# A change to a kernel

A Trainium2 kernel in raw Bass. Each change is traced through the code before it is run; then its result is given, and at the end why.

## The inputs

From the reference program:

~~~python
kernel_name = 'mk_gnn_preln_d2_gnn_r32_1899d2'
~~~

The reference program's inputs, by name, type and shape:

~~~text
x: float32 [3125, 64]
src: int32 [103125]
dst: int32 [103125]
edge_weight: float32 [103125]
L0_gnn_W0: float32 [64, 64]
L0_gnn_b0: float32 [64]
L0_gnn_W1: float32 [64, 64]
L0_gnn_b1: float32 [64]
L1_gnn_W1: float32 [128, 128]
L1_gnn_b1: float32 [128]
L1_gnn_W2: float32 [128, 64]
L1_gnn_b2: float32 [64]
~~~

## The kernel

This version passes the check below. Parts that the changes do not touch are left out, as marked.

~~~python
import concourse.bass as bass
from concourse import mybir
from contextlib import ExitStack
N = 3125
F = 64
HID = 128
E = 103125
PN = 125
NB = N // PN
TE = 128
GT = 16
GE = GT * TE
NG = -(-E // GE)
PAIRS = (NG - 1) // 2
AHEAD = 2
TILES = (NG + AHEAD) * GT
LAST = -(-(E - (NG - 1) * GE) // TE)
# ... lines 18 to 32 stand in the diff
    f32, bf16, i32 = mybir.dt.float32, mybir.dt.bfloat16, mybir.dt.int32
# ... lines 34 to 37 left out
    with ctx:
        def sb(name, shape, dt=f32):
            return ctx.enter_context(nc.sbuf_tensor(name, shape, dt))
        def sem(name):
            return ctx.enter_context(nc.semaphore(name))
# ... lines 43 to 60 stand in the diff
        w0_sb = sb("w0_sb", [F, F])
# ... lines 62 to 72 left out
        before = sb("before", [128, 128], bf16)
# ... lines 74 to 83 stand in the diff
        tabi = sb("tabi", [1, NG + AHEAD], i32)
        flag = sb("flag", [128, 6])
# ... lines 86 to 91 left out
        idx = [sb(f"idx{k}", [128, GT], i32) for k in range(2)]
# ... lines 93 to 98 stand in the diff
        def carve(words, dt=f32, parts=128):
            at[0] += words
            assert at[0] <= ARENA, at[0]
            view = arena[0:parts, at[0] - words:at[0]]
            return view if dt == f32 else view.bitcast(dt)
        BK = [carve(GT * NB // 2, bf16).rearrange("p (t b) -> p t b", b=NB) for _ in range(2)]
        BP = carve(GT * NB).rearrange("p (t b) -> p t b", b=NB)
        S1 = [carve(GT * NS // 2, bf16).rearrange("p (s t) -> p s t", t=GT) for _ in range(2)]
# ... lines 107 to 109 left out
        OD = carve(NB * W // 2, bf16).rearrange("p (w b) -> p w b", b=NB)
        WD = [[carve(NB * W // 2, bf16).rearrange("p (w b) -> p w b", b=NB) for _ in range(3)]
# ... lines 112 to 128 stand in the diff
        srcI = arena[:, TILES:2 * TILES].bitcast(i32)
        u = [arena[:, i * TILES:(i + 1) * TILES] for i in range(2, 6)]
        ui = arena[:, 6 * TILES:7 * TILES].bitcast(i32)
        PS = ctx.enter_context(nc.psum_tensor("PS", [128, 4096], f32))
        MU = PS[0:PN, 0:NB * F].rearrange("p (b f) -> p b f", b=NB)
        def bank(n):
            return PS[:, 512 * n:512 * n + 512]
# ... lines 136 to 146 stand in the diff
        consts_set = sem("consts_set")
        vec = sem("vec")
        asked, answered = sem("asked"), sem("answered")
        act = sem("act")
        base_ps, table_set = sem("base_ps"), sem("table_set")
        ranks_set, ranks_ps, ranks_checked = sem("ranks_set"), sem("ranks_ps"), sem("ranks_checked")
# ... lines 153 to 159 left out
        p_stored, q3_set, q_stored = sem("p_stored"), sem("q3_set"), sem("q_stored")
# ... lines 161 to 165 left out
        def counts(name, n=1):
            made = [sem(f"{name}{i}") for i in range(n)]
            loop_sems.extend(made)
            return made if n > 1 else made[0]
        def nth(i):
            return i + 1 + PRIMED
        primed = sem("primed")
        bucket_set, field_set, prefix_done, picked, rank_set, slot1_set, slots_done, slots_set = (
# ... lines 174 to 180 left out
        a_stored = sem("a_stored")
        a_in = [sem(f"a_in{k}") for k in range(2)]
        applied2, added2, counted, cdloc_set, cone_set = (counts(n) for n in (
            "applied2", "added2", "counted", "cdloc_set", "cone_set"))
        gathered = [sem(f"gathered{k}") for k in range(2)]
# ... lines 186 to 195 stand in the diff
            [counts(f"{n}{i}_") for i in range(3)] for n in (
                "any_rows", "any_dloc", "any_onehot", "any_sum", "any_added", "any_qidx"))
        qf_stored, any_cleared = sem("qf_stored"), sem("any_cleared")
        block = ctx.enter_context(nc.Block())
        def groups(eng, body):
            body(0, 0, 0)
# ... lines 202 to 207 stand in the diff
            eng.wait_ge(table_set if stage == 0 else ranks_checked, 1)
            return eng.value_load(oki[0:1, stage:stage + 1], min_val=0, max_val=1)
        @block.sync
        def _(sp):
# ... lines 212 to 214 left out
            sp.dma_start(yb[:, 0, :], b0.partition_broadcast(128)).then_inc(weights_in, 16)
            sp.dma_start(yb[:, 1, :], b1.partition_broadcast(128)).then_inc(weights_in, 16)
            sp.dma_start(b2b[:, :], eb2.partition_broadcast(128)).then_inc(weights_in, 16)
            sp.dma_start(w0_sb[:, :], w0T[:, :]).then_inc(weights_in, 16)
            sp.dma_start(w1_sb[:, :], w1T[:, :]).then_inc(weights_in, 16)
            sp.dma_start(W1a[:, :], W1[0:F, :]).then_inc(weights_in, 16)
# ... lines 221 to 234 stand in the diff
                             a_d[bass.ds(g, 1), :, :].rearrange("g p w -> (g p) w")).then_inc(a_in[k], 16)
            def any_indices(i):
                with sp.Fori(0, NG) as g:
                    sp.wait_ge(any_rows[i], nth(g - 1))
                    sp.dma_start(idx[0][:, :], src_t[:, bass.ds(g * GT, GT)]).then_inc(any_idx[i], 16)
            def store_table(l):
                sp.wait_ge(xt_set, l + 1)
# ... lines 242 to 247 stand in the diff
                with sp.If(fast == 0):
                    store_table(l)
                    any_indices(l)
                if l == 1:
                    with sp.If(fast == 1):
                        sp.wait_ge(xt_set, 2)
                        groups(sp, load_blocks)
            sp.wait_ge(p_set, 1)
# ... lines 256 to 285 stand in the diff
            sp.wait_ge(p_stored, 16)
            sp.wait_ge(q_tail, 16)
        @block.gpsimd
        def _(pool):
            pool.memset(ones[:, :], 1.0).then_inc(consts_set, 1)
            pool.memset(ident[:, :], 0.0).then_inc(consts_set, 1)
            pool.iota(rampi[:, :], [[1, 128]], base=0, channel_multiplier=0).then_inc(consts_set, 1)
            pool.iota(colpi[:, :], [[0, 1]], base=0, channel_multiplier=1).then_inc(consts_set, 1)
# ... lines 294 to 300 stand in the diff
                               base=-1, pattern=[[1, 128]], channel_multiplier=-1).then_inc(consts_set, 1)
            for s in loop_sems:
                pool.sem_inc(s, PRIMED)
            pool.sem_inc(primed, 1)
# ... lines 305 to 312 left out
            def any_gather(i, table, dest):
                with pool.Fori(0, NG) as g:
# ... lines 315 to 321 left out
                    if i == 2:
                        pool.wait_ge(any_qidx[i], nth(g))
                        pool.sem_inc(begun, 1)
                        for t in range(GT):
# ... lines 326 to 334 stand in the diff
                                            bass.IndirectOffsetOnAxis(ap=idx[k][:, t:t + 1], axis=0))\
                        .then_inc(gathered[k], 16)
# ... lines 337 to 346 left out
            pool.wait_ge(p_stored, 16)
            with pool.If(fast == 0):
# ... lines 349 to 355 stand in the diff
        LOG_FUNCS = [ACT.Sqrt, ACT.Sqrt, ACT.Ln]
        @block.scalar
        def _(sc):
# ... lines 359 to 368 left out
            def copy_ht():
                sc.wait_ge(ht_ps, 1)
                for c in range(0, NB, 4):
                    n = min(4, NB - c)
                    ps = PS[0:F, 128 * c:128 * c + 500][:, 0:PN * n].rearrange("f (b p) -> f b p", b=n)
                    last = nc.scalar.activation(HT[0:F, c:c + n, :], ps, ACT.Copy)
                return last
# ... lines 376 to 382 stand in the diff
                sc.wait_ge(applied, nth(g - 2))
                for c, bs in enumerate(CHUNKS):
# ... lines 385 to 393 stand in the diff
            for l in range(2):
                sc.wait_ge(mu_ps, l + 1)
# ... lines 396 to 399 left out
                if l == 0:
# ... lines 401 to 406 stand in the diff
                nc.scalar.activation(HT[0:F, :, :], aggT[0:F, 0:N].rearrange("f (p b) -> f b p", b=NB),
                                     ACT.Relu).then_inc(ht_set, 1)
# ... lines 409 to 413 left out
            for c in range(0, NB, 4):
                n = min(4, NB - c)
                ps = PS[0:F, 128 * c:128 * c + 500][:, 0:PN * n].rearrange("f (b p) -> f b p", b=n)
                last = nc.scalar.activation(HT[0:F, c:c + n, :], ps, ACT.Copy)
            last.then_inc(ht_set, 1)
            sc.wait_ge(p_ps, 1)
# ... lines 420 to 427 stand in the diff
                n = min(4, NB - c)
                ps = PS[:, 128 * c:128 * c + 500][:, 0:PN * n].rearrange("f (b p) -> f b p", b=n)
# ... lines 430 to 443 stand in the diff
            n_ask = [0]
            n_square = [0]
            def link(ins):
                n_vec[0] += 1
                ins.then_inc(vec, 1)
                ve.wait_ge(vec, n_vec[0])
# ... lines 450 to 463 left out
            def tt(o, i, j, op):
                link(ve.tensor_tensor(o, i, j, op))
            def ts(o, i, c1, op1, c2=None, op2=ALU.bypass):
                link(ve.tensor_scalar(o, i, c1, c2, op1, op2))
# ... lines 468 to 556 left out
                ve.tensor_tensor(A[:, :, :], A[:, :, :], wide(row(S)), ALU.mult).then_inc(xt_set, 1)
# ... lines 558 to 570 stand in the diff
            link(ve.tensor_copy(u[1], ui))
            link(ve.scalar_tensor_tensor(u[0], u[1], -float(NB), u[0], ALU.mult, ALU.add))
            ts(u[2], u[0], 0.0, ALU.is_lt)
            ts(u[3], u[0], float(NB), ALU.is_ge)
            tt(u[3], u[3], u[2], ALU.subtract)
            tt(u[1], u[1], u[3], ALU.add)
# ... lines 577 to 583 stand in the diff
               basef[:, :].unsqueeze(2).broadcast_to([128, NG + AHEAD, GT]), ALU.subtract)
            ve.tensor_copy(fieldT[:, :, 0], u[1])
# ... lines 586 to 592 left out
            ve.tensor_reduce(flag[:, 0:1], u[3], X, ALU.add).then_inc(norm_in, 1)
            ve.wait_ge(base_ps, 2)
            link(ve.tensor_scalar(flag[:, 1:2], PS[:, 3072:3073], float(E), None, ALU.is_equal))
            link(ve.tensor_copy(oki[0:1, 0:1], flag[0:1, 1:2]))
            link(ve.memset(rmax[:, :], 0.0))
            ve.tensor_copy(tabi[0:1, :], basef[0:1, :]).then_inc(table_set, 1)
            ve.wait_ge(x_in, 16)
            layer_norm(A[:, :, :], x_sb[:, :, :])
            ve.wait_ge(vec, n_vec[0])
            ve.sem_inc(norm_in, 1)
# ... lines 603 to 624 left out
            def rank_edges(g, k):
# ... lines 626 to 631 left out
                nc.vector.tensor_reduce(rankf[k][:, :], BP, X, ALU.add).then_inc(rank_set, 1)
                ve.wait_ge(rank_set, nth(g))
                ve.wait_ge(slots_done, nth(g - 2))
# ... lines 635 to 641 stand in the diff
                ve.wait_ge(slots_set, nth(g))
                ve.wait_ge(blocks_done[-1], nth(g - 2))
                nc.vector.tensor_tensor(OD, row_of[:, 1:1 + W, :],
                                        slots[k][:, 1, :].unsqueeze(1).broadcast_to([128, W, NB]),
                                        ALU.is_equal).then_inc(dst1_set, 1)
# ... lines 647 to 655 left out
            def add_sums(g):
                base = window(ve, g)
                ve.wait_ge(applied, nth(g))
                ve.wait_ge(added, nth(g - 1))
                win = aggT[0:F, bass.ds(base, W)]
# ... lines 661 to 679 left out
            def second_layer():
                def body(g, k, n):
# ... lines 682 to 689 left out
                    base = window(ve, g)
                    ve.wait_ge(applied2, nth(g))
                    ve.wait_ge(added2, 2 * g + PRIMED)
                    win = aggT[0:F, bass.ds(base, W)]
# ... lines 694 to 788 left out
            ve.sem_inc(norm_in, 1)
            link(ve.tensor_copy(row(Z), PS[0:PN, 3584:3584 + NB]))
            ts(row(Z), row(Z), 1.0, ALU.add, 1.0, ALU.max)
            link(ve.reciprocal(row(Z), row(Z)))
# ... lines 793 to 843 stand in the diff
            ve.wait_ge(fin_ps, 2)
            tt(A[:, :, :], MU, wide(row(Z)), ALU.mult)
            ve.tensor_tensor(A[:, :, :], A[:, :, :], x_sb[:, :, :], ALU.add).then_inc(fin_set, 1)
        @block.tensor
        def _(pe):
            mm = nc.tensor.matmul
# ... lines 850 to 856 left out
            def product(weights):
                for b in range(NB):
# ... lines 859 to 865 stand in the diff
            pe.wait_ge(norm_in, 1)
            mm(PS[:, 3072:3073], ones[:, :], flag[:, 0:1], start=True, stop=True).then_inc(base_ps, 1)
# ... lines 868 to 888 left out
            def blocks(g, k):
                pe.wait_ge(onehots_set, nth(g))
                for c, bs in enumerate(CHUNKS):
                    pe.wait_ge(blocks_set[c], nth(g - 1))
                    for i, b in enumerate(bs):
                        for part in range(3):
# ... lines 895 to 900 stand in the diff
                last.then_inc(done, 1)
            k_apply = [0]
            def first_body(g, k, n):
# ... lines 904 to 909 stand in the diff
# ... lines 910 to 931 left out
            for l in range(2):
                if l == 0:
                    fast = in_order(pe, 0)
                    with pe.If(fast == 1):
# ... lines 936 to 941 stand in the diff
                    mm(PS[:, 3072:3073], ones[:, :], flag[:, 3:4], start=True, stop=True).then_inc(ranks_ps, 1)
# ... lines 943 to 973 left out
            for c in range(0, NB, 4):
                n = min(4, NB - c)
                o = PS[:, 128 * c:128 * c + PN * n]
                mm(o, W1a[:, :], HT[0:F, c:c + n, :].rearrange("f b p -> f (b p)"), start=True, stop=False)
# ... lines 978 to 1008 stand in the diff
            for b in range(NB):
                last = mm(MU[:, b, :], RT[:, 0:N].rearrange("f (p b) -> f b p", b=NB)[:, b, :], W2_sb[:, :],
                          start=True, stop=True)
            last.then_inc(fin_ps, 1)
def kernel(**inputs):
# ... lines 1014 to 1019 left out
    dst_row, dst_t = tiles(inputs["dst"], -1)
# ... lines 1021 to 1038 left out
~~~

## The check

Each version is built for the chip and then run in the instruction-level simulator with its race detector on. The run must end, and the outputs must be finite and agree with the reference within bounds. A version can fail by a data race, a semaphore race, a deadlock, NaN or inf, wrong values, a read of memory that it has not written, or a refusal by the build. The simulator fills memory that was never written with NaN and refuses most reads of bytes that still belong to an earlier tile.

## Change 1, to the kernel above

~~~diff
--- before.py
+++ after.py
@@ -18,15 +18,18 @@
 NS = 128
 FIELDS = 5
 CB = 7
+ROUNDS = 7
+assert NG == 7 * ROUNDS + 2
 CHUNKS = [range(b, min(b + CB, NB)) for b in range(0, NB, CB)]
 W = 72
 NV = -(-N // W)
 NW = N + W
 PRIMED = 2
+QUADS = [range(b, min(b + 4, NB)) for b in range(0, NB, 4)]
 MIN_NORM = 1e-15
 MAXNORM = 1.0 - 0.004
 CLIP = 1.0 - 1e-07
-ARENA = 25200
+ARENA = 30600
 ARTANH = [1.0 / k for k in (13, 11, 9, 7, 5, 3)]
 SMALL = 0.3
 def gnn_kernel(nc, x, src_t, dst_t, w_t, dst_row, w0T, b0, w1T, b1, W1, eb1, W2, eb2, out):
@@ -43,18 +46,21 @@
         xt_d = nc.dram_tensor("xt_table", (N, F), f32, kind="Internal").ap()
         p_d = nc.dram_tensor("p_table", (N, HID), f32, kind="Internal").ap()
         qf_d = nc.dram_tensor("q_full", (N, HID), f32, kind="Internal").ap()
+        off_d = nc.dram_tensor("offset_rows", (NG, GE), bf16, kind="Internal").ap()
+        slot_d = nc.dram_tensor("slot_rows", (NG + AHEAD, 2 * NB * NS), bf16, kind="Internal").ap()
         a_d = nc.dram_tensor("adjacency", (NG, PN, NB * W), f32, kind="Internal").ap()
         q_d = nc.dram_tensor("q_table", (NW, 3 * HID), bf16, kind="Internal").ap()
         dstT = sb("dstT", [128, TILES])
         wT = sb("wT", [128, TILES])
         offT = sb("offT", [128, TILES])
-        fieldT = sb("fieldT", [128, TILES, FIELDS], bf16)
-        bktT = sb("bktT", [128, TILES], bf16)
         x_sb = sb("x_sb", [PN, NB, F])
         A = sb("A", [PN, NB, F])
-        B = sb("B", [PN, NB, F])
-        C = sb("C", [PN, NB, F])
-        HT = sb("HT", [F + 1, NB, PN])
+        Bw = sb("Bw", [128, NB * F])
+        Cw = sb("Cw", [128, NB * F])
+        HTw = sb("HTw", [128, NB * 128])
+        B = Bw[0:PN, :].rearrange("p (b f) -> p b f", b=NB)
+        C = Cw[0:PN, :].rearrange("p (b f) -> p b f", b=NB)
+        HT = HTw[0:F + 1, 0:NB * PN].rearrange("f (b p) -> f b p", b=NB)
         aggT = sb("aggT", [F + 1, NW])
         RT = sb("RT", [HID, NW])
         SQ = RT[0:F, 0:N].rearrange("f (b p) -> f b p", b=NB)
@@ -74,10 +80,10 @@
         rampi = sb("rampi", [128, 128], i32)
         ramp = sb("ramp", [128, 128])
         rampb = sb("rampb", [128, 128], bf16)
-        row_of = sb("row_of", [128, 128, NB], bf16)
-        slot_of = sb("slot_of", [128, NS, GT], bf16)
+        identb = sb("identb", [128, 128], bf16)
         colpi = sb("colpi", [128, 1], i32)
         colp = sb("colp", [128, 1])
+        colp1 = sb("colp1", [128, 1])
         vtabi = sb("vtabi", [128, NV], i32)
         vtab = sb("vtab", [128, NV])
         basef = sb("basef", [128, NG + AHEAD])
@@ -93,6 +99,8 @@
         dloc = [sb(f"dloc{k}", [128, GT]) for k in range(2)]
         rank = [sb(f"rank{k}", [128, GT], bf16) for k in range(2)]
         rankf = [sb(f"rankf{k}", [128, GT]) for k in range(2)]
+        slot_dst = sb("slot_dst", [128, NG + AHEAD, NB], bf16)
+        slot_row = [sb(f"slot_row{k}", [2 * NB, NS], bf16) for k in range(2)]
         slots = [sb(f"slots{k}", [128, FIELDS, NB], bf16) for k in range(2)]
         arena = sb("arena", [128, ARENA])
         at = [0]
@@ -112,17 +120,37 @@
               for _ in range(2)]
         AB = [carve(NB * W).rearrange("p (b w) -> p b w", w=W) for _ in range(2)]
         OC = [carve(GT * W // 2, bf16).rearrange("p (t w) -> p t w", w=W) for _ in range(2)]
+        fieldT = carve(TILES * FIELDS // 2, bf16).rearrange("p (t f) -> p t f", f=FIELDS)
+        bktT = carve(TILES // 2, bf16)
+        row_of = carve(NB * 64, bf16).rearrange("p (n b) -> p n b", b=NB)
+        slot_of = carve(NS * GT // 2, bf16).rearrange("p (s t) -> p s t", t=GT)
         at[0] = 0
-        PQ = carve(NB * HID, parts=PN).rearrange("p (b h) -> p b h", h=HID)
-        Q3 = carve(NB * 3 * HID // 2, bf16, PN).rearrange("p (b c h) -> p b c h", c=3, h=HID)
+        PQ = carve(NB * HID)[0:PN].rearrange("p (b h) -> p b h", h=HID)
+        P3 = carve(NB * 3 * HID // 2, bf16, PN).rearrange("p (b c h) -> p b c h", c=3, h=HID)
         GP = [carve(GT * HID).rearrange("p (t h) -> p t h", h=HID) for _ in range(2)]
+        early = at[0]
         H = [carve(GT * HID).rearrange("p (t h) -> p t h", h=HID) for _ in range(2)]
         O = [carve(GT * W).rearrange("p (t w) -> p t w", w=W) for _ in range(2)]
-        dbc = [carve(GE, i32, W) for _ in range(2)]
+        dbc = [carve(GE // 2, bf16, W) for _ in range(2)]
         OT = [carve(GE // 2, bf16, W) for _ in range(2)]
         qw = [carve(3 * HID // 2, bf16, W).rearrange("p (c h) -> p c h", h=HID) for _ in range(2)]
-        cloc = [carve(1, parts=W) for _ in range(2)]
-        RQ = arena[0:PN, NB * HID + NB * 3 * HID // 2:][:, 0:NB * HID].rearrange("p (b h) -> p b h", h=HID)
+        qs = [carve(3 * HID // 2, bf16, W).rearrange("p (c h) -> p c h", h=HID) for _ in range(2)]
+        OTs = [carve(NB * NS // 2, bf16, PN).rearrange("p (b s) -> p b s", s=NS) for _ in range(2)]
+        Os = [carve(NB * W).rearrange("p (b w) -> p b w", w=W) for _ in range(2)]
+        end = at[0]
+        OTd = [HTw[0:W, k * NB * NS // 2:(k + 1) * NB * NS // 2].bitcast(bf16).rearrange("p (b s) -> p b s", s=NS)
+               for k in range(2)]
+        src_bc, dst_bc = Bw[0:PN, :].bitcast(bf16), Cw[0:W, :].bitcast(bf16)
+        Hs = arena[:, 0:NB * HID].rearrange("p (b h) -> p b h", h=HID)
+        at[0] = early
+        Q3 = carve(NB * 3 * HID // 2, bf16, PN).rearrange("p (b c h) -> p b c h", c=3, h=HID)
+        assert at[0] <= early + 2 * GT * (HID + W)
+        at[0] = early + 2 * GT * (HID + W)
+        RQ = carve(NB * HID, parts=PN).rearrange("p (b h) -> p b h", h=HID)
+        at[0] = end - 2 * NB * W - NB * NS
+        QF = carve(NB * HID, parts=PN).rearrange("p (b h) -> p b h", h=HID)
+        row_i = arena[0:NG, 7 * TILES:7 * TILES + GE].bitcast(i32)
+        row_b = arena[0:NG, 7 * TILES + GE:7 * TILES + 3 * GE // 2].bitcast(bf16)
         G = GP[0][:, 0:GT // 2, :].rearrange("p t (a f) -> p (t a) f", a=2)
         M = H[0].rearrange("p t h -> p (t h)")[:, 0:GT * (F + 1)].rearrange("p (t f) -> p t f", t=GT)
         dstI = arena[:, 0:TILES].bitcast(i32)
@@ -136,11 +164,13 @@
         prefix_ps = bank(0)[:, 0:GT * NB].rearrange("p (t b) -> p t b", b=NB)
         slots_ps = bank(1)[:, 0:FIELDS * NB].rearrange("p (f b) -> p f b", b=NB)
         agg_ps = bank(2)[0:F, 0:W]
+        row_t_ps = bank(3)[0:2 * NB, 0:NS]
         cnt_ps = bank(3)[F:F + 1, 0:W]
         blocks_ps = [bank(4 + c)[:, 0:len(bs) * W].rearrange("p (b w) -> p b w", w=W)
                      for c, bs in enumerate(CHUNKS)]
         any_ps = bank(6)[:, 0:W]
-        r_ps = [bank(6 + k)[:, 0:W] for k in range(2)]
+        r_ps, rs_ps = bank(6)[:, 0:W], bank(7)[:, 0:W]
+        ts_ps = [bank(4 + i).rearrange("p (b h) -> p b h", h=HID) for i in range(2)]
         t_ps = [PS[:, 1024 * k:1024 * k + 1024].rearrange("p (t h) -> p t h", h=HID) for k in range(2)]
         row_ps = [PS[0:PN, 2048 + 512 * k:2048 + 512 * k + NB] for k in range(2)]
         edges_in, x_in, weights_in = sem("edges_in"), sem("x_in"), sem("weights_in")
@@ -186,10 +216,15 @@
         idx_in = [sem(f"idx_in{k}") for k in range(2)]
         dst_in = [sem(f"dst_in{k}") for k in range(2)]
         qwin_in = [sem(f"qwin_in{k}") for k in range(2)]
-        dloc_set, onehot_set, cloc_set, onehotT_set, t_done, t_added, relu_set, sum_done, sum_added = (
-            counts(n) for n in (
-                "dloc_set", "onehot_set", "cloc_set", "onehotT_set", "t_done", "t_added", "relu_set",
-                "sum_done", "sum_added"))
+        dloc_set, onehot_set, onehotT_set, t_done, t_added, relu_set, sum_done, rt_added = (
+            counts(n) for n in ("dloc_set", "onehot_set", "onehotT_set", "t_done", "t_added", "relu_set",
+                                "sum_done", "rt_added"))
+        slots_in = sem("slots_in")
+        src_onehot_set, s_onehots_set, s_t_done, s_relu_set, s_sum_done = (counts(n) for n in (
+            "src_onehot_set", "s_onehots_set", "s_t_done", "s_relu_set", "s_sum_done"))
+        row_done, row_set, row_saved = (counts(n) for n in ("row_done", "row_set", "row_saved"))
+        row_stored, off_in, off_set, off_stored, p3_set = (sem(n) for n in (
+            "row_stored", "off_in", "off_set", "off_stored", "p3_set"))
         any_idx, any_gathered, any_gathered_q = ([sem(f"{n}{i}") for i in range(3)] for n in (
             "any_idx", "any_gathered", "any_gathered_q"))
         any_rows, any_dloc, any_onehot, any_sum, any_added, any_qidx = (
@@ -202,6 +237,29 @@
             with eng.Fori(0, PAIRS) as j:
                 body(2 * j + 1, 1, j)
                 body(2 * j + 2, 0, j + 1)
+        def f_group(j, c):
+            return 7 * j + 2 * c
+        def s_group(j, c):
+            return 7 * j + 2 * c + 1
+        def f_added(j, c):
+            return 7 * j + (1, 3, 5, 6)[c]
+        def s_added(j, c):
+            return 7 * j + 2 * c
+        def back(j, c):
+            return (j, c - 1) if c else (j - 1, 3)
+        def ahead(j, c):
+            return (j, c + 1) if c < 3 else (j + 1, 0)
+        S_BUFFER = (0, 1, 0)
+        S_LAG = (1, 3, 2)
+        def s_ahead(j, c):
+            return {0: (j, 1), 1: (j, 2), 3: (j + 1, 0)}.get(c)
+        def rounds(eng, step):
+            for c in range(4):
+                step(0, c, c == 0, False)
+            with eng.Fori(1, ROUNDS) as j:
+                for c in range(4):
+                    step(j, c, False, False)
+            step(ROUNDS, 0, False, True)
         def window(eng, group):
             return eng.value_load(tabi[0:1, bass.ds(group, 1)], min_val=0, max_val=N - 1)
         def in_order(eng, stage):
@@ -221,14 +279,25 @@
             sp.dma_start(W1b[0:F, :], W1[F:2 * F, :]).then_inc(weights_in, 16)
             sp.dma_start(W1b[F:F + 1, :], eb1.partition_broadcast(1)).then_inc(weights_in, 16)
             sp.dma_start(W2_sb[:, :], W2[:, :]).then_inc(weights_in, 16)
-            sp.wait_ge(consts_set, 11)
+            sp.dma_start(row_i, dst_row[0:NG * GE].rearrange("(g e) -> g e", e=GE)).then_inc(off_in, 16)
+            sp.wait_ge(off_set, 1)
+            sp.dma_start(off_d[:, :], row_b).then_inc(off_stored, 16)
+            sp.wait_ge(consts_set, 13)
             sp.dma_start(q_d[N:NW, :], ZQ[:, :]).then_inc(q_tail, 16)
             def store_blocks(g, k, n):
                 sp.wait_ge(blocks_set[-1], nth(g))
                 sp.dma_start(a_d[bass.ds(g, 1), :, :].rearrange("g p w -> (g p) w"),
                              AB[k][0:PN].rearrange("p b w -> p (b w)")).then_inc(a_stored, 16)
+                store_rows(g + 1, 1 - k)
                 sp.wait_ge(a_stored, 16 * (g + 1))
                 sp.sem_inc(saved, 1)
+                sp.wait_ge(row_stored, 16 * (g + 2))
+                sp.sem_inc(row_saved, 1)
+            def store_rows(g, k):
+                sp.wait_ge(row_set, nth(g))
+                last = slot_d[bass.ds(g, 1), :]
+                sp.dma_start(last.rearrange("g (b s) -> (g b) s", s=NS), slot_row[k][:, :])\
+                    .then_inc(row_stored, 16)
             def load_blocks(g, k, n):
                 sp.wait_ge(applied2, nth(g - 2))
                 sp.dma_start(AB[k][0:PN].rearrange("p b w -> p (b w)"),
@@ -242,6 +311,10 @@
                 sp.dma_start(xt_d.rearrange("(p b) f -> p b f", b=NB), A[:, :, :]).then_inc(xt_stored, 16)
             fast = in_order(sp, 0)
             with sp.If(fast == 1):
+                sp.wait_ge(off_stored, 16)
+                store_rows(0, 0)
+                sp.wait_ge(row_stored, 16)
+                sp.sem_inc(row_saved, 1)
                 groups(sp, store_blocks)
             fast = in_order(sp, 1)
             for l in range(2):
@@ -256,30 +329,44 @@
             sp.dma_start(p_d.rearrange("(p b) f -> p b f", b=NB), PQ).then_inc(p_stored, 16)
             with sp.If(fast == 0):
                 sp.wait_ge(q_set, 1)
-                sp.dma_start(qf_d.rearrange("(p b) f -> p b f", b=NB), PQ).then_inc(qf_stored, 16)
+                sp.dma_start(qf_d.rearrange("(p b) f -> p b f", b=NB), QF).then_inc(qf_stored, 16)
                 any_indices(2)
                 sp.wait_ge(qf_stored, 16)
-            def load_windows(g, k):
-                sp.wait_ge(relu_set, nth(2 * (g - 2) + 1))
+            def load_edges(j, c):
+                i, k, g = 4 * j + c, c % 2, f_group(j, c)
+                sp.wait_ge(relu_set, nth(2 * (i - 2) + 1))
                 sp.dma_start(idx[k][:, :], src_t[:, bass.ds(g * GT, GT)]).then_inc(idx_in[k], 16)
                 base = window(sp, g)
-                sp.wait_ge(onehotT_set, nth(g - 2))
-                sp.dma_start(dbc[k], dst_row[bass.ds(g * GE, GE)].partition_broadcast(W)).then_inc(dst_in[k], 16)
-                sp.wait_ge(t_done, nth(2 * (g - 2) + 1))
+                sp.wait_ge(onehotT_set, nth(i - 2))
+                sp.dma_start(dbc[k], off_d[bass.ds(g, 1), :].rearrange("g e -> (g e)").partition_broadcast(W))\
+                    .then_inc(dst_in[k], 16)
+                sp.wait_ge(t_done, nth(2 * (i - 2) + 1))
                 sp.dma_start(qw[k].rearrange("p c h -> p (c h)"), q_d[bass.ds(base, W), :])\
                     .then_inc(qwin_in[k], 16)
+            def load_slots(j, c):
+                m, g = 3 * j + c, s_group(j, c)
+                row = slot_d[bass.ds(g, 1), :].rearrange("g s -> (g s)")
+                base = window(sp, g)
+                sp.wait_ge(s_onehots_set, nth(m - 1))
+                sp.dma_start(src_bc, row[0:NB * NS].partition_broadcast(PN)).then_inc(slots_in, 16)
+                sp.dma_start(dst_bc, row[NB * NS:2 * NB * NS].partition_broadcast(W)).then_inc(slots_in, 16)
+                sp.wait_ge(s_sum_done, nth(m - S_LAG[c]))
+                sp.dma_start(qs[S_BUFFER[c]].rearrange("p c h -> p (c h)"), q_d[bass.ds(base, W), :])\
+                    .then_inc(slots_in, 16)
+            def load_step(j, c, first, last):
+                if not last:
+                    if s_ahead(j, c):
+                        load_slots(*s_ahead(j, c))
+                    load_edges(*ahead(j, c))
             with sp.If(fast == 1):
                 sp.wait_ge(q3_set, 1)
                 sp.dma_start(q_d[0:N, :].rearrange("(p b) f -> p (b f)", b=NB),
                              Q3.rearrange("p b c f -> p (b c f)")).then_inc(q_stored, 16)
                 sp.wait_ge(q_stored, 16)
                 sp.wait_ge(q_tail, 16)
-                load_windows(0, 0)
-                load_windows(1, 1)
-                groups(sp, lambda g, k, n: load_windows(g + AHEAD, k))
-                for k in range(2):
-                    for s, uses in ((idx_in, 1), (dst_in, 1), (qwin_in, 1)):
-                        sp.wait_ge(s[k], 16 * (PAIRS + 2 - k))
+                load_slots(0, 0)
+                load_edges(0, 0)
+                rounds(sp, load_step)
             sp.wait_ge(fin_set, 1)
             sp.dma_start(out.rearrange("(p b) f -> p b f", b=NB), A[:, :, :]).then_inc(out_stored, 16)
             sp.wait_ge(out_stored, 16)
@@ -294,7 +381,10 @@
             pool.iota(vtabi[:, :], [[W, NV]], base=0, channel_multiplier=0).then_inc(consts_set, 1)
             pool.memset(onesb[:, :], 1.0).then_inc(consts_set, 1)
             pool.memset(before[:, :], 1.0).then_inc(consts_set, 1)
-            pool.wait_ge(consts_set, 9)
+            pool.memset(identb[:, :], 0.0).then_inc(consts_set, 1)
+            pool.wait_ge(consts_set, 10)
+            pool.affine_select(out=identb[:, :], in_=identb[:, :], compare_op=ALU.not_equal, fill=1.0,
+                               base=0, pattern=[[-1, 128]], channel_multiplier=1).then_inc(consts_set, 1)
             pool.affine_select(out=ident[:, :], in_=ident[:, :], compare_op=ALU.not_equal, fill=1.0,
                                base=0, pattern=[[-1, 128]], channel_multiplier=1).then_inc(consts_set, 1)
             pool.affine_select(out=before[:, :], in_=before[:, :], compare_op=ALU.is_ge, fill=0.0,
@@ -326,9 +416,10 @@
                             pool.indirect_dma_start(GP[1][:, t, :], None, qf_d[:, :],
                                                     bass.IndirectOffsetOnAxis(ap=idx[1][:, t:t + 1], axis=0))\
                                 .then_inc(any_gathered_q[i], 16)
-            def gather(g, k, n):
-                pool.wait_ge(idx_in[k], 16 * (n + 1))
-                pool.wait_ge(relu_set, nth(2 * (g - 2) + 1))
+            def gather(j, c, first, last):
+                i, k = 4 * j + c, c % 2
+                pool.wait_ge(idx_in[k], 8 * (i - k) + 16)
+                pool.wait_ge(relu_set, nth(2 * (i - 2) + 1))
                 pool.sem_inc(begun, 1)
                 for t in range(GT):
                     pool.indirect_dma_start(GP[k][:, t, :], None, p_d[:, :],
@@ -349,7 +440,7 @@
                 pool.wait_ge(qf_stored, 16)
                 any_gather(2, p_d, GP[0])
             with pool.If(fast == 1):
-                groups(pool, gather)
+                rounds(pool, gather)
         Y_FUNCS = [ACT.Sqrt, ACT.Tanh, ACT.Sqrt]
         EXP_FUNCS = [ACT.Sqrt, ACT.Tanh, ACT.Sqrt]
         LINEAR_FUNCS = [ACT.Sqrt, ACT.Ln, ACT.Sqrt, ACT.Tanh, ACT.Sqrt]
@@ -376,7 +467,12 @@
             def take_slots(g, k):
                 sc.wait_ge(slots_done, nth(g))
                 sc.wait_ge(onehots_set, nth(g - 2))
+                nc.scalar.activation(slot_dst[:, bass.ds(g, 1), :], slots_ps[:, 1:2, :], ACT.Copy)
                 nc.scalar.activation(slots[k][:, :, :], slots_ps, ACT.Copy).then_inc(slots_set, 1)
+            def take_rows(g, k):
+                sc.wait_ge(row_done, nth(g))
+                sc.wait_ge(row_saved, nth(g - 2))
+                nc.scalar.activation(slot_row[k][:, :], row_t_ps, ACT.Copy).then_inc(row_set, 1)
             def evict(g, k, n):
                 take_slots(g + 1, 1 - k)
                 sc.wait_ge(saved, nth(g - 2))
@@ -385,9 +481,10 @@
                     sc.wait_ge(blocks_done[c], nth(g))
                     nc.scalar.activation(AB[k][:, bs[0]:bs[-1] + 1, :], blocks_ps[c], ACT.Copy)\
                         .then_inc(blocks_set[c], 1)
+                take_rows(g + 1, 1 - k)
             answer([ACT.Sqrt])
             sc.wait_ge(primed, 1)
-            sc.wait_ge(consts_set, 11)
+            sc.wait_ge(consts_set, 13)
             copy_ht().then_inc(ht_set, 1)
             answer(Y_FUNCS)
             answer(EXP_FUNCS)
@@ -401,6 +498,7 @@
                     fast = in_order(sc, 0)
                     with sc.If(fast == 1):
                         take_slots(0, 0)
+                        take_rows(0, 0)
                         groups(sc, evict)
                     fast = in_order(sc, 1)
                 sc.wait_ge(sq_set, 2 * l + 1)
@@ -420,8 +518,7 @@
             nc.scalar.activation(PQ, PS[0:PN, 0:NB * HID].rearrange("p (b h) -> p b h", b=NB),
                                  ACT.Copy).then_inc(p_set, 1)
             sc.wait_ge(q_ps, 1)
-            sc.wait_ge(p_stored, 16)
-            nc.scalar.activation(PQ, PS[0:PN, 0:NB * HID].rearrange("p (b h) -> p b h", b=NB),
+            nc.scalar.activation(QF, PS[0:PN, 0:NB * HID].rearrange("p (b h) -> p b h", b=NB),
                                  ACT.Copy).then_inc(q_set, 1)
             sc.wait_ge(self_ps, 1)
             for c in range(0, NB, 4):
@@ -430,14 +527,30 @@
                 last = nc.scalar.activation(RT[:, 0:N].rearrange("f (p b) -> f b p", b=NB)[:, c:c + n, :],
                                             ps, ACT.Relu)
             last.then_inc(self_set, 1)
-            def relu_messages(g, k, n):
-                sc.wait_ge(sum_done, nth(g - 2))
+            def relu_gathered(j, c):
+                i, k = 4 * j + c, c % 2
+                sc.wait_ge(sum_done, nth(i - 2))
                 for half in range(2):
-                    sc.wait_ge(t_added, nth(2 * g + half))
+                    sc.wait_ge(t_added, nth(2 * i + half))
                     part = slice(8 * half, 8 * half + 8)
                     nc.scalar.activation(H[k][:, part, :], GP[k][:, part, :], ACT.Relu).then_inc(relu_set, 1)
+            def relu_slots(j, c):
+                m = 3 * j + c
+                sc.wait_ge(s_sum_done, nth(m - 1))
+                for q, bs in enumerate(QUADS):
+                    sc.wait_ge(s_t_done, nth(len(QUADS) * m + q))
+                    nc.scalar.activation(Hs[:, bs[0]:bs[-1] + 1, :], ts_ps[q % 2][:, 0:len(bs), :], ACT.Relu)\
+                        .then_inc(s_relu_set, 1)
+            def relu_step(j, c, first, last):
+                if not first:
+                    relu_gathered(*back(j, c))
+                if c < 3:
+                    relu_slots(j, c)
             with sc.If(fast == 1):
-                groups(sc, relu_messages)
+                sc.wait_ge(q_stored, 16)
+                sc.wait_ge(p3_set, 1)
+                rounds(sc, relu_step)
+                relu_gathered(ROUNDS, 0)
         @block.vector
         def _(ve):
             n_vec = [0]
@@ -558,13 +671,14 @@
             ve.memset(HT[F:F + 1, :, :], 1.0).then_inc(consts_set, 1)
             ve.memset(ZQ[:, :], 0.0).then_inc(consts_set, 1)
             ve.wait_ge(edges_in, 48)
-            ve.wait_ge(consts_set, 11)
+            ve.wait_ge(consts_set, 13)
             link(ve.tensor_copy(dstT[:, :], dstI))
             ve.tensor_copy(ramp[:, :], rampi[:, :])
             link(ve.tensor_copy(rampb[:, :], rampi[:, :]))
-            ve.tensor_copy(row_of[:, :, :], rampb[:, :].unsqueeze(2).broadcast_to([128, 128, NB]))
-            ve.tensor_copy(slot_of[:, :, :], rampb[:, 0:NS].unsqueeze(2).broadcast_to([128, NS, GT]))
+            ve.tensor_copy(row_of, rampb[:, :].unsqueeze(2).broadcast_to([128, 128, NB]))
+            ve.tensor_copy(slot_of, rampb[:, 0:NS].unsqueeze(2).broadcast_to([128, NS, GT]))
             ve.tensor_copy(colp[:, :], colpi[:, :])
+            ve.tensor_scalar(colp1[:, :], colpi[:, :], 1.0, None, ALU.add)
             link(ve.tensor_copy(vtab[:, :], vtabi[:, :]))
             link(ve.tensor_copy(u[0], srcI))
             ts(ui, u[0], 1.0 / NB, ALU.mult)
@@ -577,7 +691,11 @@
             link(ve.scalar_tensor_tensor(u[0], u[3], -float(NB), u[0], ALU.mult, ALU.add))
             ts(u[2], dstT[:, :], 0.0, ALU.is_ge)
             link(ve.scalar_tensor_tensor(u[0], u[0], 1.0, u[2], ALU.add, ALU.mult))
-            ts(bktT[:, :], u[0], -1.0, ALU.add)
+            ts(bktT, u[0], -1.0, ALU.add)
+            ve.wait_ge(off_in, 16)
+            ts(flag[0:NG, 5:6], row_i[:, 0:1], 0.0, ALU.max)
+            ve.tensor_scalar(row_b, row_i, flag[0:NG, 5:6], None, ALU.subtract).then_inc(off_set, 1)
+            ve.wait_ge(off_set, 1)
             ve.wait_ge(base_ps, 1)
             link(ve.tensor_scalar(basef[:, :], PS[:, 3584:3584 + NG + AHEAD], 0.0, None, ALU.max))
             tt(offT[:, :].rearrange("p (g t) -> p g t", t=GT), dstT[:, :].rearrange("p (g t) -> p g t", t=GT),
@@ -635,7 +753,7 @@
                 nc.vector.tensor_copy(rank[k][:, :], rankf[k][:, :]).then_inc(rankb_set, 1)
                 nc.vector.tensor_tensor(rmax[:, :], rmax[:, :], rankf[k][:, :], ALU.max)
                 ve.wait_ge(rankb_set, nth(g))
-                nc.vector.tensor_tensor(S1[k], slot_of[:, :, :],
+                nc.vector.tensor_tensor(S1[k], slot_of,
                                         rank[k][:, :].unsqueeze(1).broadcast_to([128, NS, GT]),
                                         ALU.is_equal).then_inc(slot1_set, 1)
             def slot_onehots(g, k):
@@ -793,51 +911,80 @@
             tt(x_sb[:, :, :], x_sb[:, :, :], b2b[P_, :].unsqueeze(1).broadcast_to([PN, NB, F]), ALU.add)
             link(ve.memset(RT[:, N:NW], 0.0))
             ve.wait_ge(q_set, 1)
-            link(ve.tensor_copy(Q3[:, :, 0, :], PQ))
-            tt(RQ, PQ, Q3[:, :, 0, :], ALU.subtract)
+            link(ve.tensor_copy(Q3[:, :, 0, :], QF))
+            tt(RQ, QF, Q3[:, :, 0, :], ALU.subtract)
             link(ve.tensor_copy(Q3[:, :, 1, :], RQ))
             tt(RQ, RQ, Q3[:, :, 1, :], ALU.subtract)
             ve.tensor_copy(Q3[:, :, 2, :], RQ).then_inc(q3_set, 1)
             ve.wait_ge(q3_set, 1)
+            ve.wait_ge(p_stored, 16)
+            link(ve.tensor_copy(P3[:, :, 0, :], PQ))
+            tt(PQ, PQ, P3[:, :, 0, :], ALU.subtract)
+            link(ve.tensor_copy(P3[:, :, 1, :], PQ))
+            tt(PQ, PQ, P3[:, :, 1, :], ALU.subtract)
+            ve.tensor_copy(P3[:, :, 2, :], PQ).then_inc(p3_set, 1)
+            ve.wait_ge(p3_set, 1)
             ve.wait_ge(self_set, 1)
-            def destinations(g, k, n):
-                ve.wait_ge(onehot_set, nth(g - 2))
+            def destinations(j, c):
+                i, k, g = 4 * j + c, c % 2, f_group(j, c)
+                ve.wait_ge(onehot_set, nth(i - 2))
                 nc.vector.tensor_copy(dloc[k][:, :], offT[:, bass.ds(g * GT, GT)]).then_inc(dloc_set, 1)
-                ve.wait_ge(onehotT_set, nth(g - 2))
-                nc.vector.tensor_scalar(cloc[k], colp[0:W, :], basef[0:W, bass.ds(g, 1)], None,
-                                        ALU.add).then_inc(cloc_set, 1)
-                ve.wait_ge(dloc_set, nth(g))
-                ve.wait_ge(sum_done, nth(g - 2))
+                ve.wait_ge(dloc_set, nth(i))
+                ve.wait_ge(sum_done, nth(i - 2))
                 nc.vector.tensor_tensor(O[k], ramp[:, 0:W].unsqueeze(1).broadcast_to([128, GT, W]),
                                         dloc[k][:, :].unsqueeze(2).broadcast_to([128, GT, W]),
                                         ALU.is_equal).then_inc(onehot_set, 1)
-                ve.wait_ge(dst_in[k], 16 * (n + 1))
-                ve.wait_ge(cloc_set, nth(g))
-                ve.wait_ge(t_done, nth(2 * (g - 2) + 1))
-                nc.vector.tensor_scalar(OT[k], dbc[k], cloc[k], None, ALU.is_equal).then_inc(onehotT_set, 1)
-            def add_q(g, k, n):
-                ve.wait_ge(gathered[k], 16 * GT * (n + 1))
+                ve.wait_ge(dst_in[k], 8 * (i - k) + 16)
+                ve.wait_ge(t_done, nth(2 * (i - 2) + 1))
+                nc.vector.tensor_scalar(OT[k], dbc[k], colp[0:W, :], None, ALU.is_equal)\
+                    .then_inc(onehotT_set, 1)
+            def slot_rows(j, c):
+                m, k, g = 3 * j + c, S_BUFFER[c], s_group(j, c)
+                ve.wait_ge(slots_in, 48 * (m + 1))
+                ve.wait_ge(s_sum_done, nth(m - S_LAG[c]))
+                nc.vector.tensor_scalar(OTs[k].rearrange("p b s -> p (b s)"), src_bc, colp[0:PN, :], None,
+                                        ALU.is_equal)
+                nc.vector.tensor_scalar(OTd[k].rearrange("p b s -> p (b s)"), dst_bc, colp1[0:W, :], None,
+                                        ALU.is_equal)
+                nc.vector.tensor_tensor(Os[k], ramp[:, 1:1 + W].unsqueeze(1).broadcast_to([128, NB, W]),
+                                        slot_dst[:, bass.ds(g, 1), :].rearrange("p g b -> p (g b)")
+                                        .unsqueeze(2).broadcast_to([128, NB, W]),
+                                        ALU.is_equal).then_inc(s_onehots_set, 1)
+            def add_q(j, c):
+                i, k = 4 * j + c, c % 2
+                ve.wait_ge(gathered[k], 8 * GT * (i - k) + 16 * GT)
                 for half in range(2):
-                    ve.wait_ge(t_done, nth(2 * g + half))
+                    ve.wait_ge(t_done, nth(2 * i + half))
                     part = GP[k][:, 8 * half:8 * half + 8, :]
                     nc.vector.tensor_tensor(part, part, t_ps[half], ALU.add).then_inc(t_added, 1)
-            def add_messages(g, k):
+            def add_messages(g, q, ps):
                 base = window(ve, g)
-                ve.wait_ge(sum_done, nth(g))
-                ve.wait_ge(sum_added, nth(g - 1))
+                ve.wait_ge(rt_added, nth(q - 1))
                 win = RT[:, bass.ds(base, W)]
-                nc.vector.tensor_tensor(win, win, r_ps[k], ALU.add).then_inc(sum_added, 1)
+                nc.vector.tensor_tensor(win, win, ps, ALU.add).then_inc(rt_added, 1)
+            def add_gathered(j, c):
+                ve.wait_ge(sum_done, nth(4 * j + c))
+                add_messages(f_group(j, c), f_added(j, c), r_ps)
+            def add_slots(j, c):
+                ve.wait_ge(s_sum_done, nth(3 * j + c))
+                add_messages(s_group(j, c), s_added(j, c), rs_ps)
+            def add_step(j, c, first, last):
+                if c > 0:
+                    add_slots(j, c - 1)
+                if not last:
+                    if s_ahead(j, c):
+                        slot_rows(*s_ahead(j, c))
+                    destinations(*ahead(j, c))
+                if not first:
+                    add_gathered(*back(j, c))
+                add_q(j, c)
             with ve.If(fast == 1):
-                destinations(0, 0, 0)
-                destinations(1, 1, 0)
-                add_q(0, 0, 0)
-                with ve.Fori(0, PAIRS) as j:
-                    for g, k, n in ((2 * j + 1, 1, j), (2 * j + 2, 0, j + 1)):
-                        destinations(g + 1, 1 - k, n + (1 if k else 0))
-                        add_q(g, k, n)
-                        add_messages(g - 1, 1 - k)
-                add_messages(NG - 1, (NG - 1) % 2)
-                ve.wait_ge(sum_added, nth(NG - 1))
+                slot_rows(0, 0)
+                destinations(0, 0)
+                rounds(ve, add_step)
+                add_slots(ROUNDS, 0)
+                add_gathered(ROUNDS, 0)
+                ve.wait_ge(rt_added, nth(f_added(ROUNDS, 0)))
             with ve.If(fast == 0):
                 any_order(2)
             ve.sem_inc(fin_ps, 1)
@@ -859,7 +1006,7 @@
                     last = mm(MU[:, b, :], HT[0:F, b, :], weights, start=True, stop=True)
                 return last
             pe.wait_ge(edges_in, 48)
-            pe.wait_ge(consts_set, 11)
+            pe.wait_ge(consts_set, 13)
             pe.wait_ge(vec, 1)
             mm(PS[:, 3584:3584 + NG + AHEAD], ones[0:1, :], dstT[0:1, :].rearrange("p (g t) -> p g t", t=GT)[:, :, 0],
                start=True, stop=True).then_inc(base_ps, 1)
@@ -895,6 +1042,11 @@
                             last = mm(blocks_ps[c][:, i, :], OS[k][:, :, b], WD[k][part][:, :, b],
                                       start=(part == 0), stop=(part == 2))
                     last.then_inc(blocks_done[c], 1)
+            def slot_rows(g, k):
+                pe.wait_ge(slots_set, nth(g))
+                pe.wait_ge(row_set, nth(g - 1))
+                mm(row_t_ps, slots[k][:, 0:2, :].rearrange("p f b -> p (f b)"), identb[:, :], start=True, stop=True)\
+                    .then_inc(row_done, 1)
             def apply(done):
                 for b in range(NB):
                     last = mm(agg_ps, A[:, b, :], AB[k_apply[0]][0:PN, b, :], start=(b == 0), stop=(b == NB - 1))
@@ -904,6 +1056,7 @@
                 prefix(g + 2, k)
                 fill_slots(g + 1, 1 - k)
                 blocks(g, k)
+                slot_rows(g + 1, 1 - k)
                 pe.wait_ge(blocks_set[-1], nth(g))
                 pe.wait_ge(added, nth(g - 1))
                 k_apply[0] = k
@@ -936,6 +1089,7 @@
                         prefix(0, 0)
                         prefix(1, 1)
                         fill_slots(0, 0)
+                        slot_rows(0, 0)
                         pe.wait_ge(xt_set, 1)
                         groups(pe, first_body)
                     pe.wait_ge(ranks_set, 1)
@@ -978,31 +1132,67 @@
                 last = mm(o, W1b[:, :], HT[:, c:c + n, :].rearrange("f b p -> f (b p)"), start=False, stop=True)
             last.then_inc(self_ps, 1)
             pe.wait_ge(self_set, 1)
-            def spread_q(g, k, n):
-                pe.wait_ge(onehotT_set, nth(g))
-                pe.wait_ge(qwin_in[k], 16 * (n + 1))
+            def spread_q(j, c):
+                i, k = 4 * j + c, c % 2
+                pe.wait_ge(onehotT_set, nth(i))
+                pe.wait_ge(qwin_in[k], 8 * (i - k) + 16)
                 for half in range(2):
-                    pe.wait_ge(t_added, nth(2 * (g - 1) + half))
-                    for i in range(8):
-                        t = 8 * half + i
-                        for c in range(3):
-                            last = mm(t_ps[half][:, i, :], OT[k][:, TE * t:TE * t + TE], qw[k][:, c, :],
-                                      start=(c == 0), stop=(c == 2))
+                    pe.wait_ge(t_added, nth(2 * (i - 1) + half))
+                    for e in range(8):
+                        t = 8 * half + e
+                        for part in range(3):
+                            last = mm(t_ps[half][:, e, :], OT[k][:, TE * t:TE * t + TE], qw[k][:, part, :],
+                                      start=(part == 0), stop=(part == 2))
                     last.then_inc(t_done, 1)
-            def sum_messages(g, k):
-                pe.wait_ge(onehot_set, nth(g))
-                pe.wait_ge(relu_set, nth(2 * g + 1))
-                pe.wait_ge(sum_added, nth(g - 2))
+            def sum_gathered(j, c):
+                i, k = 4 * j + c, c % 2
+                pe.wait_ge(onehot_set, nth(i))
+                pe.wait_ge(relu_set, nth(2 * i + 1))
+                if not (isinstance(j, int) and i == 0):
+                    pe.wait_ge(rt_added, nth(f_added(*back(j, c))))
                 for t in range(GT):
-                    last = mm(r_ps[k], H[k][:, t, :], O[k][:, t, :], start=(t == 0), stop=(t == GT - 1))
+                    last = mm(r_ps, H[k][:, t, :], O[k][:, t, :], start=(t == 0), stop=(t == GT - 1))
                 last.then_inc(sum_done, 1)
+            def spread_slots(j, c, q):
+                m, k, n = 3 * j + c, S_BUFFER[c], len(QUADS)
+                if q == 0:
+                    pe.wait_ge(s_onehots_set, nth(m))
+                    pe.wait_ge(slots_in, 48 * (m + 1))
+                pe.wait_ge(s_relu_set, nth(n * m + (q - 2 if q > 1 else -1)))
+                for i, b in enumerate(QUADS[q]):
+                    for part in range(3):
+                        mm(ts_ps[q % 2][:, i, :], OTs[k][:, b, :], P3[:, b, part, :], start=(part == 0), stop=False)
+                    for part in range(3):
+                        last = mm(ts_ps[q % 2][:, i, :], OTd[k][:, b, :], qs[k][:, part, :],
+                                  start=False, stop=(part == 2))
+                last.then_inc(s_t_done, 1)
+            def sum_slots(j, c, q):
+                m, k, n = 3 * j + c, S_BUFFER[c], len(QUADS)
+                if q == 0 and not (isinstance(j, int) and m == 0):
+                    pe.wait_ge(rt_added, nth(s_added(j, c - 1) if c else s_added(j - 1, 2)))
+                pe.wait_ge(s_relu_set, nth(n * m + q))
+                for b in QUADS[q]:
+                    last = mm(rs_ps, Hs[:, b, :], Os[k][:, b, :], start=(b == 0), stop=(b == NB - 1))
+                if q == n - 1:
+                    last.then_inc(s_sum_done, 1)
+            def sum_step(j, c, first, last):
+                if c < 3:
+                    for q in range(4):
+                        spread_slots(j, c, q)
+                        if q:
+                            sum_slots(j, c, q - 1)
+                if not first:
+                    sum_gathered(*back(j, c))
+                spread_q(j, c)
+                if c < 3:
+                    for q in range(4, len(QUADS)):
+                        spread_slots(j, c, q)
+                        sum_slots(j, c, q - 1)
+                    sum_slots(j, c, len(QUADS) - 1)
             with pe.If(fast == 1):
-                spread_q(0, 0, 0)
-                with pe.Fori(0, PAIRS) as j:
-                    for g, k, n in ((2 * j + 1, 1, j), (2 * j + 2, 0, j + 1)):
-                        spread_q(g, k, n)
-                        sum_messages(g - 1, 1 - k)
-                sum_messages(NG - 1, (NG - 1) % 2)
+                pe.wait_ge(p3_set, 1)
+                rounds(pe, sum_step)
+                sum_gathered(ROUNDS, 0)
             with pe.If(fast == 0):
                 any_order(2)
             pe.wait_ge(fin_ps, 1)
~~~

### Trace

1. The hunks in order.
- Constants: `ROUNDS`, `QUADS`, `ARENA` 25200 to 30600.
- Tensors: DRAM `off_d`, `slot_d`; B, C, HT become views of `Bw`, `Cw`, `HTw`; `fieldT`, `bktT`, `row_of`, `slot_of` move into the arena; `identb`, `colp1`, `slot_dst`, `slot_row` are new.
- Arena: third-phase layout with P3, QF, qs, OTs, Os, Hs; `row_i` and `row_b` are hand-placed views.
- PSUM: `row_t_ps` bank 3, `ts_ps` banks 4 and 5, `r_ps` 6, `rs_ps` 7.
- Semaphores and index helpers for slot groups.
- SP: offset rows, slot rows, new loads. Pool: `identb`, gather by rounds. Scalar: `take_rows`, QF, slot relus. Vector: `row_b`, P3, `slot_rows`, `add_step`. PE: `slot_rows`, `spread_slots`, `sum_step`.

2. Constants. NG = ceil(103125/2048) = 51 = 7*7+2, PAIRS = 25, TILES = 848. Groups 7j+{0,2,4,6} are gathered and 7j+{1,3,5} go by slots; round 7 step 0 takes 49 and 50. All 51 are covered once.

3. Arena, third phase, in words: PQ to 3200, P3 8000, GP 12096 (`early`), H 16192, O 18496, dbc 20544, OT 22592, qw 22976, qs 23360, OTs 26560, Os 30160. That is under 30600. Q3 is 12096..16896, RQ 18496..21696, QF 23360..26560.
First phase: the printed carves before `fieldT` are 13900 words plus hidden lines 107-109. The old total was at most 25200, so the hidden part is at most 11300; the four new carves add 5168, at most 30368. The assertion holds.

4. SBUF outside the arena: 20672 bytes leave, while about 300+256+4+2650+512 and 21600 arrive, net about 4.6 KB. Some tensors are left out, so no exact total can be formed; the large visible ones total near 197 KB.

5. `consts_set`: Pool gives 8 before its wait and vector 2, which meets 10; three affine selects make 13. Every printed wait for 11 became 13. Closed.

6. Does `row_i` (words 5936..7984) or `row_b` (7984..9008) hit live data during setup? `u` and `ui` end at 5936 and `fieldT` starts at or above 13900. Vector waits `off_in` before reading `row_i`, and SP waits `off_set` before reading `row_b`. The setup side closes.

7. When may words 7984..9008 be reused? SP issues `sp.dma_start(off_d[:, :], row_b).then_inc(off_stored, 16)`, a read of partitions 0..50. The first-phase carves start again at 0: BK 400, BP 800, S1 2848, hidden h, OD of 900, WD of 5400. With h = 0, WD spans 3748..9148 and contains all of `row_b`. With h up to 4236, `row_b` lies inside WD; with a larger h it meets OD or the hidden buffers. In every case first-phase working buffers cover it.

8. Who waits on `off_stored`? Only SP: `sp.wait_ge(off_stored, 16)` in the fast branch. The semaphore is new, so unprinted, untouched lines cannot wait on it. In the first phase SP's knowledge reaches other engines only through `row_saved` and `saved`.
Scalar waits `row_saved, nth(g - 2)` in `take_rows`. For g = 0 and 1 that is 1 and 2, met by PRIMED = 2. The first real wait is `take_rows(2)`, at the end of `evict(1)`. `saved` is first really needed in `evict(2)`.

9. Could vector still be held before its first group writes? It waits on `off_in` and `off_set`, both before the store completes, then `base_ps`, `x_in` and the layer norm. For OD it waits `slots_set, nth(g)` and `blocks_done[-1], nth(g - 2)`, primed for groups 0 and 1. `slots_set` for 0 comes from `take_slots(0, 0)`, and for 1 from the head of `evict(0)`; neither follows an `off_stored` wait. So both buffer parities are first written in groups 0 and 1 with no edge from the end of the `row_b` read.
Could a later DMA on the SP queue supply it? The `q_tail` store follows, but its printed waits are SP's, and the Trainium skill says a DMA's completion is known only by its own full semaphore. The write-after-read is unordered. The time spent in layer norm makes a wrong byte unlikely but adds no edge.

10. Slot rows. `row_t_ps` uses partitions 0..49 of bank 3 and `cnt_ps` partition 64, another quadrant. PE waits `row_set, nth(g-1)` before overwriting. `slots[k]` is reused by `take_slots(g+2)`, issued in `evict(g+1)` after scalar saw `row_done` for g+1 in `evict(g)`; PE had finished reading group g by then. `store_rows` reaches group 51, inside 53 rows. Values are small integers, exact in bf16. Closed.

11. Q3 against O and H: O[0] starts at 16192, inside Q3 while its store runs. Vector calls `slot_rows(0, 0)` first, whose `slots_in` 48 comes from SP after `q_stored`; scalar waits `q_stored` before H. PQ is overwritten only after `p_stored`, and Hs after `p3_set`. OTd overwrites HT after `self_set`. All ordered.

12. Rounds. Slot m = 3j+c runs 0..21 with buffers 0,1,0 and lags 1,3,2, each the last use of that buffer. `slots_in` 48(m+1) cannot mix, since load m+1 waits `s_onehots_set` of m. RT additions run 0,1,2,3,4,5,6 within a round; round 7 gives 49 for slots and 50 gathered. `8 * (i - k) + 16` equals 16 per use.

13. Deadlock check. Step (0,0): vector prepares slot 1 and edge 1, PE spreads slot 0 and edge 0, scalar relus slot 0. Step (0,1): scalar relus edge 0, PE sums it, and vector's `destinations(0,2)` waits that sum. In (0,2), `sum_slots` waits addition 2, made at vector's step head. In (3,3), PE sums edge 14 after addition 24, made in (3,2). (7,0) prepares nothing ahead. No cycle appears.

14. Values: an empty slot has source 0 and destination 0; `colp1` and `ramp[1:1+W]` never match 0, so it adds nothing. A padded destination gives a negative offset, never matching `colp`. Spread banks 4 and 5 are guarded by `s_relu_set` of q-2.

15. The step 9 fault holds on every schedule as a missing order, and its accesses come in the first groups, before the new rounds. The rest closes. The forecast is a data race between the `off_d` store reading `row_b` and the first-phase writes over the same arena words; the doubt is whether the detector flags accesses that lie far apart in time.

Verdict before the run: it fails with a data race (chance of passing: 36 in 100).

### Result

The version failed with a data race.

~~~text
RaceCondition: Single-core race (core 0)
WRITE(arena) without proper synchronization with prior op READ(arena) that updates off_stored to 16, but this WRITE only waited on off_stored >= 0. The prior op is SDMA packets on HWDGE queue of SP (qSPDynamicHW) engines 0,1,2 (#14 on engine 0).
Prior Instruction I-67 :  SP DMACopy wait:S[off_set]>=1 out=[dt.bfloat16@offset_rows_set:[[2048, 51], [1, 2048]]] in=[dt.bfloat16@arena_set+15968:[[61200, 51], [1, 2048]]] queue=qSPDynamicHW mode=Copy oob_is_err=True cce_op=AluOpType.bypass single_packet=False ant_dge_precooked=True  update:S[off_stored]+=16
Current Instruction I-2555 : DVE TensorTensor wait:S[blocks_done3]>=1 out=[dt.bfloat16@arena_set+16096:[[61200, 128], [1, 1800]]] in=[dt.bfloat16@arena_set+43313:[[61200, 128], [1, 1800]], dt.bfloat16@slots0_set+25:[[125, 128], [0, 72], [1, 25]]] op=AluOpType.is_equal  update:S[dst1_set0]++1
~~~

## Trying a fix

Step 9 of the trace found this. `off_stored` belongs to the prior SP read I-67 of `row_b` at bf16 offset 15968, word 7984. The racing DVE write I-2555 is `OD` at 16096, word 8048, with `off_stored` known only as 0. Vector needs the 16, which it can wait for before raising `table_set`.

~~~diff
--- before.py
+++ after.py
@@ -714,4 +714,5 @@
             link(ve.tensor_copy(oki[0:1, 0:1], flag[0:1, 1:2]))
             link(ve.memset(rmax[:, :], 0.0))
+            ve.wait_ge(off_stored, 16)
             ve.tensor_copy(tabi[0:1, :], basef[0:1, :]).then_inc(table_set, 1)
             ve.wait_ge(x_in, 16)
~~~

Every later vector write now follows the full completion of the `row_b` read, and engines that pass `in_order(eng, 0)` inherit that order through `table_set`. The store needs only `off_set`, which vector raises earlier, so no cycle arises. No count or arena size changes. The risk is a second fault further on, in slot rows or the new rounds, that this early race kept from running; the recounted buffers and semaphores there appear to close. Chance of passing: 71 in 100.

The patched version passed the check.

The patch cures the fault: the run confirms that the detector accepts the order and that the outputs agree, in the simulator only, as the patched version was not run on a chip. The wait stands before the layer norm, earlier than the `OD` write of the message needs. No part of the change is lost, and the printed lines show no other place to mend.

## Why change 1 failed

The deciding rule comes from the Trainium skill's DMA page: the full count of a DMA's own semaphore shows that it has finished, its reads of the source included, and a smaller count does not. No printed wait brought that count, or any other order after those reads, to the `OD` write.

Before the change the printed setup had no DMA that read from the arena. `dstI` and `srcI` lay there, filled by edge loads on left-out lines, and vector waited `edges_in` for 48 before it used them.

A chip has the same hazard and could store one-hot values as offsets; the layer norm in between orders nothing (not run).

The trace in hindsight. The forecast of the trace was right. Steps 7 to 9 decided it, and their finding holds. One reason in step 9 is stricter than a read needs: within one ring, a later packet's write comes after an earlier packet's read, so the completion of a later DMA on the same rings could also order the overwrite. No printed wait brings such a completion to vector before the first groups, so the finding stands. Steps 3 and 7 bounded the left-out carves as h; the message gives `OD` at word 8048, so h = 8048 - 2848 = 5200, within the stated 11300 and in the "larger h" case that meets `OD`. Step 4 had no full total for SBUF space; the builds settle it. The pass of the patched version settles, for the simulator and the path that its inputs take, the doubts closed in steps 10 to 14. The closing doubt is settled too: the detector flagged this pair although the accesses lie far apart in the program.

To carry over. When a change stages a DMA's source in memory that a later phase reuses, find an order from that DMA's reads to the first overwriting instruction, most simply a wait on its full completion, and count the primed semaphores as no order for the first groups.
